# A change to a kernel

A Trainium2 kernel in raw Bass. Each change is traced through the code before it is run; then its result is given, and at the end why.

## The inputs

The reference program's inputs, by name, type and shape:

~~~text
L0_attn_x: float32 [8, 512, 256]
L0_attn_in_proj_w: float32 [256, 1024]
L0_attn_conv_w: float32 [512, 1, 4]
L0_attn_conv_b: float32 [512]
L0_attn_x_proj_w: float32 [512, 160]
L0_attn_dt_proj_w: float32 [128, 512]
L0_attn_dt_proj_b: float32 [512]
L0_attn_out_proj_w: float32 [512, 256]
L0_attn_A_log: float32 [512, 16]
L0_attn_D_param: float32 [512]
L0_ffn_ln1_w: float32 [256]
L0_ffn_ln2_w: float32 [256]
L0_ffn_Wq: float32 [256, 256]
L0_ffn_Wk: float32 [256, 256]
L0_ffn_Wv: float32 [256, 256]
L0_ffn_Wo: float32 [256, 256]
L0_ffn_A: float32 [256, 16]
L0_ffn_B: float32 [16, 1024]
L0_ffn_W_in_base: float32 [1024, 256]
L0_ffn_W_up_base: float32 [1024, 256]
L0_ffn_W_down: float32 [256, 1024]
L1_attn_Wq: float32 [256, 128]
L1_attn_Wk: float32 [256, 128]
L1_attn_Wv: float32 [256, 256]
L1_attn_Wgk1: float32 [256, 16]
L1_attn_Wgk2: float32 [16, 128]
L1_attn_bgk2: float32 [128]
L1_attn_Wg: float32 [256, 256]
L1_attn_g_norm_weight: float32 [64]
L1_attn_Wo: float32 [256, 256]
L1_ffn_router_w: float32 [32, 256]
L1_ffn_gate_w: float32 [32, 96, 256]
L1_ffn_up_w: float32 [32, 96, 256]
L1_ffn_down_w: float32 [32, 256, 96]
~~~

## The kernel

This version passes the check below. Parts that the changes do not touch are left out, as marked.

~~~python
from contextlib import ExitStack
import numpy as np
import concourse.bass as bass
from concourse import mybir
F32 = mybir.dt.float32
BF16 = mybir.dt.bfloat16
ALU = mybir.AluOpType
ACT = mybir.ActivationFunctionType
AX = mybir.AxisListType
P = 128
BATCH, SEQ, HID = 8, 512, 256
NT = SEQ // P
NF = HID // P
INTER, NSTATE, DTRANK, KCONV = 512, 16, 128, 4
NCT = INTER // P
NSSM = DTRANK + 2 * NSTATE
HEADS, HD, RANK, FFN = 16, 16, 16, 1024
# ... lines 18 to 23 left out
NFT = FFN // P
NMT = EXPERTS * EI // P
# ... lines 26 to 31 stand in the diff
    ("ln1", NF), ("ln2", NF),
# ... lines 33 to 56 left out
class Ring:
    def __init__(self, sem, name, banks, jobs):
        self.banks, self.jobs = banks, jobs
        self.index = {key: j for j, (key, _) in enumerate(jobs)}
        self.ready = Signal(sem(name + "_ready"), len(jobs))
        self.freed = {}
        for e in ("act", "dve"):
            n = sum(1 for _, c in jobs if c == e)
# ... lines 65 to 67 left out
        for _, e in jobs:
# ... lines 69 to 90 left out
def rest_jobs():
# ... lines 92 to 101 left out
    for f in range(NFT):
# ... lines 103 to 107 left out
    jobs += [("dS", c, "dve") for c in range(NCHUNK - 1)] + [("AT", t, "dve") for t in range(NT)]
# ... lines 109 to 111 left out
    for f in range(NFT, NWT):
        jobs += [("gate", f, "act"), ("up", f, "dve"), ("share", f, "dve")]
    return [((name, i), e) for name, i, e in jobs]
def scan_jobs():
    jobs = [("T", c, "act") for c in range(NF)] + [("hid", c, "act") for c in range(NCT)]
    jobs += [("gate", c, "act") for c in range(NCT)] + [("ssm", i, "act") for i in range(2)]
# ... lines 118 to 120 left out
def build(nc, counted, x, w, wt, mod_b, wo, g_gk2, g_norm, out):
    with ExitStack() as ctx:
# ... lines 123 to 181 left out
        bcT = sb("bcT", SEQ, parts=2 * NSTATE)
        xn = drive_all[:, 0:NT * HID].rearrange("p (t d) -> p t d", t=NT)
        ssm = decay_all[:, 0:NT * NSSM].rearrange("p (t n) -> p t n", t=NT)
# ... lines 185 to 198 left out
        NSLOT = 3
        wslot = sb("wslot", NSLOT * WT)[:, :].rearrange("p (s n) -> p s n", s=NSLOT)
        R = sb("rest", 20 * SEQ)
# ... lines 202 to 255 left out
        bc_in = [Signal(sem(f"bc_in{i}"), 16 * NSTATE // 4) for i in range(2)]
        pair_used = Signal(sem("pair_used"), NSTATE // 2, primed=True)
        NU = NSTATE // 2 * NCT
# ... lines 259 to 262 left out
        w_in = [Signal(sem(f"w_in{i}"), 16 * len(range(i, NWT, NSLOT))) for i in range(NSLOT)]
# ... lines 264 to 268 left out
        sv = Steps(sem("scan_dve_steps"), "scan_v", counted)
        sp_ = Steps(sem("scan_pool_steps"), "scan_p", counted)
        sa = Steps(sem("scan_act_steps"), "scan_a", counted)
        rv = Steps(sem("rest_dve_steps"), "rest_v", counted)
        rp = Steps(sem("rest_pool_steps"), "rest_p", counted)
        ra = Steps(sem("rest_act_steps"), "rest_a", counted)
        mark = {}
        bc_dram = nc.dram_tensor("bc_dram", [2 * NSTATE, SEQ], F32).ap()
# ... lines 277 to 284 left out
        def _(sp):
            sp.sem_inc(out_stored.sem, out_stored.per)
            sp.dma_start(res[:, :], w).then_inc(weights_in, 16)
            sp.dma_start(modb[:, :], mod_b).then_inc(weights_in, 16)
            sp.dma_start(gk2[:, :], g_gk2).then_inc(weights_in, 16)
            sp.dma_start(gnorm[:, :], g_norm.partition_broadcast(P)).then_inc(weights_in, 16)
# ... lines 291 to 314 stand in the diff
            g = nc.gpsimd
# ... lines 316 to 346 left out
            def power(steps, turn, out_, in_, scale, eps, n):
                s = steps.step(g.tensor_scalar(out_, in_, scale, eps, ALU.mult, ALU.add).then_inc(steps.sem, 1))
# ... lines 349 to 354 stand in the diff
                pool.wait_ge(sv.sem, sv.named(turn, "a_ss"))
                apart(pool)
                s = sp_.step(g.tensor_scalar(a_ss[:, 0:NT], a_ss[:, 0:NT], 1.0 / DTRANK, 1e-6, ALU.mult, ALU.add).then_inc(sp_.sem, 1))
# ... lines 358 to 364 stand in the diff
                    s1 = sp_.step(g.tensor_scalar(dt[:, c], sp_exp[:, c], 1.0, -1.0, ALU.add, ALU.add).then_inc(sp_.sem, 1))
                    pool.wait_ge(sa.sem, sa.named(turn, f"sp_log{c}"))
                    pool.wait_ge(sp_.sem, sp_.at(turn, s1))
                    s = sp_.step(g.tensor_tensor(dt[:, c], sp_log[:, c], dt[:, c], ALU.subtract).then_inc(sp_.sem, 1))
                    pool.wait_ge(sp_.sem, sp_.at(turn, s))
# ... lines 370 to 380 stand in the diff
                        g.tensor_tensor(yacc[:, c], drive[:, slot, 0], drive[:, slot, 1], ALU.add).then_inc(unit_added.sem, 1)
                    else:
# ... lines 383 to 390 stand in the diff
                marked("rs0", s)
                pool.wait_ge(rp.sem, rp.at(turn, s))
                s = rp.step(g.tensor_tensor(rs2[:, :], rs[:, :], rs[:, :], ALU.mult).then_inc(rp.sem, 1))
                pool.wait_ge(rp.sem, rp.at(turn, s))
                s = rp.step(g.tensor_tensor(rs2[:, :], rs2[:, :], mv[:, :, 1], ALU.mult).then_inc(rp.sem, 1))
# ... lines 396 to 409 stand in the diff
                pool.wait_ge(ra.sem, ra.named(turn, "g_log"))
                pool.wait_ge(rp.sem, rp.at(turn, s))
                s = rp.step(g.tensor_tensor(cs, g_log, cs, ALU.subtract).then_inc(rp.sem, 1))
                pool.wait_ge(rp.sem, rp.at(turn, s))
# ... lines 414 to 420 stand in the diff
                    rows = slice(h * GK, (h + 1) * GK)
                    s = rp.step(g.tensor_copy(qbd[rows, :, h, :], gq[rows, :].rearrange("p (c i) -> p c i", c=NCHUNK)).then_inc(rp.sem, 1))
                    pool.wait_ge(rp.sem, rp.at(turn, s))
                    apart(pool)
                marked("qbd", s)
                pool.wait_ge(B.freed_sem(("gg", 1)), B.freed_at(turn, ("gg", 1)))
# ... lines 427 to 446 stand in the diff
            act.sem_inc(A.freed["act"].sem, A.freed["act"].per)
# ... lines 448 to 454 left out
            def empty(ring, turn, key, dst, func=ACT.Copy, src=None, **kw):
                act.wait_ge(ring.ready.sem, ring.filled_at(turn, key))
# ... lines 457 to 475 stand in the diff
                    src = b[:, :].rearrange("p (t n) -> p t n", t=2)[:, :, 0:NSSM]
# ... lines 477 to 498 stand in the diff
                    for n in range(2):
# ... lines 500 to 507 stand in the diff
                    a.activation(xT[:, c], b[:, :], ACT.Identity, scale=ln1[:, c:c + 1])
# ... lines 509 to 515 stand in the diff
                        width = (i // HEADS + 1) * P
# ... lines 517 to 521 left out
                    if i >= 2 and i % 2 == 0:
                        j = i - 2
                        width = (j // HEADS + 1) * P
# ... lines 525 to 542 stand in the diff
                empty(B, turn, ("low", 0), lowT[0:RANK, :], src=lambda b: b[0:RANK, :])
                act.wait_ge(B.ready.sem, B.filled_at(turn, ("gk", 0)))
                b = B.bank(("gk", 0))
                s = ra.step(a.activation(g_abs, b[:, :], ACT.Abs, bias=g_bias).then_inc(ra.sem, 1))
                a.activation(g_relu, b[:, :], ACT.Relu, bias=g_nbias[:, :], scale=-1.0).then_inc(B.freed_sem(("gk", 0)), 1)
                act.wait_ge(ra.sem, ra.at(turn, s))
                s = marked("g_exp", ra.step(a.activation(g_abs, g_abs, ACT.Exp, scale=-1.0).then_inc(ra.sem, 1)))
                empty(B, turn, ("gq", 0), gq)
                empty(B, turn, ("gkey", 0), gkey)
                act.wait_ge(ra.sem, ra.at(turn, s))
                marked("g_log", ra.step(a.activation(g_log, g_abs, ACT.Ln, bias=1.0).then_inc(ra.sem, 1)))
# ... lines 554 to 598 stand in the diff
            for signal in (A.freed["dve"], B.freed["dve"], d_free, xa_free, pair_used, inner_ready):
# ... lines 600 to 614 left out
            def normalise(steps, turn, dst, src, mv_, r, s):
                dve.wait_ge(steps.sem, steps.at(turn, s))
                for t in range(NT):
# ... lines 618 to 630 stand in the diff
                    for k in range(1, KCONV):
# ... lines 632 to 638 stand in the diff
                marked("a_ss", s)
                dve.wait_ge(sp_.sem, sp_.named(turn, "a_rr"))
                dve.wait_ge(A.freed_sem(("ssm", 1)), A.freed_at(turn, ("ssm", 1)))
                s = sv.step(d.tensor_tensor(ssm[:, :, 0:DTRANK], ssm[:, :, 0:DTRANK], bc2(a_ss[:, 0:NT], DTRANK), ALU.mult).then_inc(sv.sem, 1))
# ... lines 643 to 656 stand in the diff
                    if unit >= 2:
                        dve.wait_ge(unit_added.sem, unit_added.at(turn, unit - 1))
# ... lines 659 to 688 stand in the diff
                    s = rv.step(d.tensor_tensor(xb[:, t], xb[:, t], D[i][:, :].rearrange("p (t n) -> p t n", t=2), ALU.add).then_inc(rv.sem, 1))
                dve.wait_ge(rv.sem, rv.at(turn, s))
# ... lines 691 to 696 stand in the diff
                s = normalise(rv, turn, nrm, xa, mv, rs, s)
# ... lines 698 to 702 left out
                dve.wait_ge(rp.sem, rp.named(turn, "rs2"))
# ... lines 704 to 710 stand in the diff
                    d.tensor_copy(kT[:, i], b[:, :]).then_inc(B.freed_sem(("k", i)), 1)
                for i in range(2):
# ... lines 713 to 719 stand in the diff
                    dve.wait_ge(pv_done.sem, pv_done.at(turn, (t + 1) * HEADS))
# ... lines 721 to 726 left out
                for i in range(n + 2):
# ... lines 728 to 733 left out
                    if i >= 2 and i % 2 == 1:
# ... lines 735 to 739 left out
                        b = B.bank(("PT", j))
# ... lines 741 to 756 stand in the diff
                    dve.wait_ge(B.freed_sem(("gate", f)), B.freed_at(turn, ("gate", f)))
                    dve.wait_ge(down_done.sem, down_done.at(turn, f - 1))
                    s = rv.step(d.tensor_tensor(inner[:, f % 2], act_gate[:, f % 2], b[:, :], ALU.mult).then_inc(rv.sem, 1))
# ... lines 760 to 772 stand in the diff
                dve.wait_ge(rv.sem, rv.at(turn, s))
# ... lines 774 to 780 left out
                dve.wait_ge(ra.sem, ra.named(turn, "e_kg"))
# ... lines 782 to 785 left out
                dve.wait_ge(ra.sem, ra.named(turn, "g_dec"))
# ... lines 787 to 793 stand in the diff
                    ins = d.tensor_tensor(state[:, c + 1], b[:, 0:GHV], blockdiag[:, :], ALU.mult)
# ... lines 795 to 800 left out
                for t in range(NT):
# ... lines 802 to 808 stand in the diff
                marked("g_ss", s)
                dve.wait_ge(rp.sem, rp.named(turn, "g_rr"))
                for t in range(NT):
                    dve.wait_ge(B.freed_sem(("GO", t)), B.freed_at(turn, ("GO", t)))
                    s = rv.step(d.tensor_tensor(go[:, t].rearrange("p (h n) -> p h n", h=GH), go[:, t].rearrange("p (h n) -> p h n", h=GH), bc2(g_ss[:, t * GH:(t + 1) * GH], GV), ALU.mult).then_inc(rv.sem, 1))
# ... lines 814 to 820 stand in the diff
# ... lines 821 to 823 left out
# ... lines 824 to 830 stand in the diff
# ... lines 831 to 838 left out
                dve.wait_ge(ra.sem, ra.named(turn, "rt_e"))
# ... lines 840 to 871 left out
# ... lines 872 to 878 stand in the diff
# ... lines 879 to 886 left out
# ... lines 887 to 901 stand in the diff
# ... lines 902 to 929 left out
            def token_product(ring, turn, name, src, weights, width, parts):
                for i in range(2):
                    pe.wait_ge(ring.last_sem((name, i)), ring.last_at(turn, (name, i)))
                    b = ring.bank((name, i))
                    for j in range(2):
                        t = 2 * i + j
                        for c in range(parts):
                            m = t_.matmul(b[:, j * 256:j * 256 + width], src[:, c, t * P:(t + 1) * P], weights[:, c],
# ... lines 938 to 963 stand in the diff
                pe.wait_ge(inner_ready.sem, inner_ready.at(turn, f + 1))
                slot = wslot[:, f % NSLOT]
# ... lines 966 to 969 left out
            def mlp_tile(turn, f, src, extra):
                pe.wait_ge(w_in[f % NSLOT].sem, w_in[f % NSLOT].at(turn, 16 * (f // NSLOT + 1)))
                slot = wslot[:, f % NSLOT]
# ... lines 973 to 975 left out
            def rest_part(turn):
# ... lines 977 to 981 left out
# ... lines 982 to 988 stand in the diff
                for i in range(n + 3):
# ... lines 990 to 1001 left out
                    if i >= 3:
# ... lines 1003 to 1007 left out
                        for k in range(t + 1):
# ... lines 1009 to 1028 stand in the diff
                product(B, turn, ("low", 0), [(g_gk1[:, c], xT[:, c]) for c in range(NF)], rows=RANK)
                pe.wait_ge(B.freed_sem(("low", 0)), B.freed_at(turn, ("low", 0)))
                product(B, turn, ("gk", 0), [(gk2[:, :], lowT[0:RANK, :])])
                product(B, turn, ("gq", 0), [(g_q[:, c], xT[:, c]) for c in range(NF)])
# ... lines 1033 to 1039 stand in the diff
                for c in range(NCHUNK - 1):
                    half = slice((c % 2) * CHUNK, (c % 2 + 1) * CHUNK)
                    product(B, turn, ("dS", c), [(kd_tok[half, c // 2], gv[half, c // 2])], cols=slice(0, GHV))
                pe.wait_ge(rp.sem, rp.named(turn, "qbd"))
                for t in range(NT):
                    pe.wait_ge(B.last_sem(("AT", t)), B.last_at(turn, ("AT", t)))
                    b = B.bank(("AT", t))
                    for j in range(2):
                        c = 2 * t + j
# ... lines 1049 to 1055 stand in the diff
                    pe.wait_ge(B.last_sem(("GO", t)), B.last_at(turn, ("GO", t)))
                    b = B.bank(("GO", t))
                    apart(pe)
                    for j in range(2):
# ... lines 1060 to 1062 left out
                        for h in range(GH):
# ... lines 1064 to 1075 stand in the diff
                pe.wait_ge(B.last_sem(("rt", 0)), B.last_at(turn, ("rt", 0)))
                b = B.bank(("rt", 0))
                for t in range(NT):
                    for c in range(NF):
# ... lines 1080 to 1086 stand in the diff
                for f in range(NFT, NWT + 1):
                    if f < NWT:
                        mlp_tile(turn, f, xT, [])
                        m = f - NFT
# ... lines 1091 to 1102 stand in the diff
def kernel(**inputs):
# ... lines 1104 to 1123 left out
    w = np.concatenate([packed[n] for n, _ in RESIDENT], axis=1)
# ... lines 1125 to 1137 left out
    for _ in range(2):
        nc = _bacc.Bacc("TRN2", target_bir_lowering=False, num_devices=1)
        args = {k: nc.dram_tensor(k, v.shape, mybir.dt.from_np(v.dtype), kind="ExternalInput").ap() for k, v in arrays.items()}
        args["out"] = nc.dram_tensor("out", (BATCH, SEQ, HID), F32, kind="ExternalOutput").ap()
# ... lines 1142 to 1144 left out
~~~

## The check

Each version is built for the chip and then run in the instruction-level simulator with its race detector on. The run must end, and the outputs must be finite and agree with the reference within bounds. A version can fail by a data race, a semaphore race, a deadlock, NaN or inf, wrong values, a read of memory that it has not written, or a refusal by the build. The simulator fills memory that was never written with NaN and refuses most reads of bytes that still belong to an earlier tile. The race detector takes semaphore waits and drains, with what follows from them, as order. Queue order serves between TensorE's matmuls and transposes, except in the row-tile case below; on another engine it does not order a compute instruction's write after an earlier compute instruction's read, whatever the distance. It also counts as data races, when nothing orders them, two engines on one PSUM bank and 32-partition quadrant, reads included; two matmuls from different row tiles of one tiling mode into one bank and quadrant; and two Pool instructions in which different Q7 cores both read or both write the same 16 partitions, the cores being counted from each operand's start partition. A wait on an engine's compute instruction covers its earlier compute instructions. Most reads of SBUF or PSUM bytes last written under another tensor's name are refused, padding included.

## Change 1, to the kernel above

~~~diff
--- before.py
+++ after.py
@@ -26,6 +26,21 @@
 NWT = NFT + NMT
 WT = 2 * NF * P + HID
 MASKED = -3.0e38
+ATT, MLP, MLP_END, GLA, MOE, TURN_END = 22, 152, 202, 204, 240, 372
+AT = {"ln": 3, "in": 8, "conv": 14, "u": 36, "ssm": 42, "dtn": 54, "dt": 68, "units": 100, "out": 336, "end": 346}
+def att(i):
+    return ATT + 1.9 * (i + 1)
+def mlp(f):
+    return MLP + 6 * (f + 1) if f < NFT else MOE + 5.4 * (f - NFT + 1)
+def unit_at(unit):
+    return AT["units"] + (AT["out"] - 6 - AT["units"]) * unit / (NSTATE // 2 * NCT)
+def weave(rest, scan):
+    start = next(scan)
+    for position in rest:
+        while start is not None and start <= position:
+            start = next(scan, None)
+    while start is not None:
+        start = next(scan, None)
 RESIDENT = [
     ("m_in", NF * 2 * INTER), ("m_x", NCT * NSSM), ("m_dt", INTER), ("m_out", NCT * HID),
     ("conv_w", NCT * KCONV), ("conv_b", NCT), ("dt_b", NCT), ("a_log", NCT * NSTATE), ("skip", NCT),
@@ -291,24 +306,32 @@
             sp.dma_start(area(0, SEQ).rearrange("p (c n) -> p c n", c=NF),
                          wo.rearrange("(c p) n -> p c n", p=P)).then_inc(weights_in, 16)
             def scan_in(turn):
+                yield 0
                 sp.wait_ge(xa_free.sem, xa_free.at(turn, 0))
                 sp.dma_start(xa, x[bass.ds(turn, 1)].rearrange("b (t p) d -> p (b t) d", p=P)).then_inc(x_in.sem, 16)
+                yield AT["dtn"] + 3
                 sp.wait_ge(A.freed_sem(("bcT", 0)), A.freed_at(turn, ("bcT", 0)))
                 sp.dma_start(bc_dram, bcT[:, :]).then_inc(bc_out.sem, 16)
                 sp.wait_ge(bc_out.sem, bc_out.at(turn, 16))
                 for pair in range(NSTATE // 2):
+                    yield unit_at(NCT * (pair - 1)) + 4 if pair > 1 else AT["dtn"] + 3
                     sp.wait_ge(pair_used.sem, pair_used.at(turn, pair - 1))
                     rows = bc_dram.rearrange("(g n) t -> g n t", g=2)[:, 2 * pair:2 * pair + 2, :]
                     sp.dma_start(bc[:, pair % 2], rows.partition_broadcast(P)).then_inc(bc_in[pair % 2].sem, 16)
             def rest_io(turn):
                 for f in range(NWT):
+                    yield mlp(f - NSLOT) if f >= NFT + NSLOT or NSLOT <= f < NFT else MLP_END if f >= NFT else 1
                     sp.wait_ge(down_done.sem, down_done.at(turn, f - NSLOT + 1 if f >= NSLOT else max(g for g in range(NWT) if g % NSLOT == f) + 1 - NWT))
                     sp.dma_start(wslot[:, f % NSLOT, :], wt[f]).then_inc(w_in[f % NSLOT].sem, 16)
+                yield TURN_END - 5
                 sp.wait_ge(rv.sem, rv.named(turn, "x_out"))
                 sp.dma_start(out[bass.ds(turn, 1)].rearrange("b (t p) d -> p (b t) d", p=P), xb).then_inc(out_stored.sem, 16)
-            with sp.Fori(0, BATCH) as turn:
-                scan_in(turn)
-                rest_io(turn)
+            for _ in scan_in(0):
+                pass
+            with sp.Fori(0, BATCH - 1) as turn:
+                weave(rest_io(turn), scan_in(turn + 1))
+            for _ in rest_io(BATCH - 1):
+                pass
             sp.wait_ge(out_stored.sem, out_stored.at(BATCH - 1, 16))
         @block.gpsimd
         def _(pool):
@@ -349,6 +372,8 @@
                 pool.wait_ge(steps.sem, steps.at(turn, s))
                 return steps.step(g.tensor_tensor(out_, out_, minus_half[:, 0:n], ALU.pow).then_inc(steps.sem, 1))
             def scan_part(turn):
+                sp_.n = 0
+                yield AT["ln"]
                 pool.wait_ge(sv.sem, sv.named(turn, "a_mv"))
                 apart(pool)
                 marked("a_rs", power(sp_, turn, a_rs[:, :], a_mv[:, :, 1], 1.0, 1e-5, NT))
@@ -358,7 +383,7 @@
                 s = sp_.step(g.tensor_scalar(a_ss[:, NT:3 * NT], a_ss[:, NT:3 * NT], 1.0 / NSTATE, 1e-6, ALU.mult, ALU.add).then_inc(sp_.sem, 1))
                 pool.wait_ge(sp_.sem, sp_.at(turn, s))
                 marked("a_rr", sp_.step(g.tensor_tensor(a_ss[:, :], a_ss[:, :], minus_half[:, 0:3 * NT], ALU.pow).then_inc(sp_.sem, 1)))
-                yield
+                yield AT["dt"]
                 for c in range(NCT):
                     pool.wait_ge(sa.sem, sa.named(turn, f"sp_exp{c}"))
                     apart(pool)
@@ -370,11 +395,12 @@
                     s = sp_.step(g.tensor_tensor(dt[:, c], dt[:, c], sp_exp[:, c], ALU.add).then_inc(sp_.sem, 1))
                     pool.wait_ge(sp_.sem, sp_.at(turn, s))
                     marked(f"dt{c}", sp_.step(g.tensor_tensor(dt[:, c], dt[:, c], sp_relu[:, c], ALU.add).then_inc(sp_.sem, 1)))
-                    yield
+                    yield AT["dt"] + (c + 1) * 5
                 pool.wait_ge(sp_.sem, sp_.at(turn, s + 1))
                 apart(pool)
                 marked("decay_zero", sp_.step(g.memset(decay_all[:, 0:4 * SEQ:SEQ], 0.0).then_inc(sp_.sem, 1)))
                 for unit in range(NU):
+                    yield unit_at(unit) + 4
                     c, slot = unit % NCT, unit % 2
                     pool.wait_ge(unit_done.sem, unit_done.at(turn, unit + 1))
                     if unit < NCT:
@@ -383,8 +409,8 @@
                         s = sp_.step(g.tensor_tensor(drive[:, slot, 0], drive[:, slot, 0], drive[:, slot, 1], ALU.add).then_inc(sp_.sem, 1))
                         pool.wait_ge(sp_.sem, sp_.at(turn, s))
                         g.tensor_tensor(yacc[:, c], yacc[:, c], drive[:, slot, 0], ALU.add).then_inc(unit_added.sem, 1)
-                    yield
             def rest_part(turn):
+                rp.n = 0
                 pool.wait_ge(rv.sem, rv.named(turn, "mv0"))
                 apart(pool)
                 s = power(rp, turn, rs[:, :], mv[:, :, 1], 1.0, 1e-5, NT)
@@ -396,14 +422,14 @@
                 pool.wait_ge(rp.sem, rp.at(turn, s))
                 apart(pool)
                 marked("rs2", power(rp, turn, rs2[:, :], rs2[:, :], 1.0, 1e-6, NT))
-                yield
+                yield MLP_END - 2
                 pool.wait_ge(rv.sem, rv.named(turn, "mv1"))
                 apart(pool)
                 marked("rs1", power(rp, turn, rs[:, :], mv[:, :, 1], 1.0, 1e-5, NT))
                 pool.wait_ge(rv.sem, rv.named(turn, "att_done"))
                 apart(pool)
                 marked("qbd0", rp.step(g.memset(R[:, 11 * SEQ:15 * SEQ], 0.0).then_inc(rp.sem, 1)))
-                yield
+                yield GLA
                 pool.wait_ge(ra.sem, ra.named(turn, "g_exp"))
                 apart(pool)
                 s = rp.step(g.tensor_scalar(cs, g_abs, 1.0, -1.0, ALU.add, ALU.add).then_inc(rp.sem, 1))
@@ -414,7 +440,7 @@
                 s = rp.step(g.tensor_tensor(cs, cs, g_abs, ALU.add).then_inc(rp.sem, 1))
                 pool.wait_ge(rp.sem, rp.at(turn, s))
                 marked("g_soft", rp.step(g.tensor_tensor(g_log, cs, g_relu, ALU.add).then_inc(rp.sem, 1)))
-                yield
+                yield GLA + 1
                 pool.wait_ge(rv.sem, rv.named(turn, "qg"))
                 apart(pool)
                 for h in range(GH):
@@ -427,20 +453,21 @@
                 for t in range(NT):
                     s = rp.step(g.tensor_tensor(gg[:, t].rearrange("p (h n) -> p h n", h=GH), gg[:, t].rearrange("p (h n) -> p h n", h=GH), gnorm[:, :].unsqueeze(1).broadcast_to([P, GH, GV]), ALU.mult).then_inc(rp.sem, 1))
                 marked("gg", s)
-                yield
+                yield GLA + 14
                 pool.wait_ge(rv.sem, rv.named(turn, "g_ss"))
                 apart(pool)
                 marked("g_rr", power(rp, turn, g_ss[:, :], g_ss[:, :], 1.0 / GV, 1e-5, NT * GH))
-                yield
+                yield GLA + 26
                 pool.wait_ge(rv.sem, rv.named(turn, "mv2"))
                 apart(pool)
                 marked("rsm", power(rp, turn, rs[:, :], mv[:, :, 1], 1.0, 1e-5, NT))
-                yield
-            with pool.Fori(0, BATCH) as turn:
-                for _ in scan_part(turn):
-                    pass
-                for _ in rest_part(turn):
-                    pass
+                yield TURN_END
+            for _ in scan_part(0):
+                pass
+            with pool.Fori(0, BATCH - 1) as turn:
+                weave(rest_part(turn), scan_part(turn + 1))
+            for _ in rest_part(BATCH - 1):
+                pass
         @block.scalar
         def _(act):
             a = nc.scalar
@@ -457,19 +484,21 @@
                 b = ring.bank(key)
                 a.activation(dst, b[:, :] if src is None else src(b), func, **kw).then_inc(ring.freed_sem(key), 1)
             def scan_part(turn):
+                sa.n = 0
+                yield AT["in"] + 1
                 for c in range(NF):
                     empty(A, turn, ("T", c), xnT[:, c])
                 for c in range(NCT):
                     empty(A, turn, ("hid", c), hid[:, c, KCONV - 1:])
-                    yield
+                    yield AT["in"] + 2 * c + 2
                 for c in range(NCT):
                     empty(A, turn, ("gate", c), sgate[:, c], ACT.Silu)
-                yield
+                yield AT["u"]
                 for c in range(NCT):
                     act.wait_ge(sv.sem, sv.named(turn, f"conv{c}"))
                     s = sa.step(a.activation(u[:, c], dt[:, c], ACT.Silu, bias=conv_b[:, c:c + 1]).then_inc(sa.sem, 1))
                 marked("u", s)
-                yield
+                yield AT["ssm"] + 1
                 for i in range(2):
                     act.wait_ge(A.ready.sem, A.filled_at(turn, ("ssm", i)))
                     b = A.bank(("ssm", i))
@@ -477,22 +506,25 @@
                     s = sa.step(a.activation(ssm_sq[:, 2 * i:2 * i + 2], src, ACT.Square).then_inc(sa.sem, 1))
                     a.activation(ssm[:, 2 * i:2 * i + 2], src, ACT.Copy).then_inc(A.freed_sem(("ssm", i)), 1)
                 marked("ssm_sq", s)
-                yield
+                yield AT["dtn"] + 1
                 empty(A, turn, ("dtT", 0), dtnT[:, :])
                 empty(A, turn, ("bcT", 0), bcT[:, :], src=lambda b: b[0:2 * NSTATE, :])
                 for c in range(NCT):
+                    if c % 2 == 0:
+                        yield AT["dtn"] + 5 + 2 * c
                     act.wait_ge(A.ready.sem, A.filled_at(turn, ("dtp", c)))
                     b = A.bank(("dtp", c))
                     s = sa.step(a.activation(sp_exp[:, c], b[:, :], ACT.Abs, bias=dt_b[:, c:c + 1]).then_inc(sa.sem, 1))
                     a.activation(sp_relu[:, c], b[:, :], ACT.Relu, bias=dt_b[:, c:c + 1]).then_inc(A.freed_sem(("dtp", c)), 1)
                     act.wait_ge(sa.sem, sa.at(turn, s))
                     marked(f"sp_exp{c}", sa.step(a.activation(sp_exp[:, c], sp_exp[:, c], ACT.Exp, scale=-1.0).then_inc(sa.sem, 1)))
+                yield AT["dtn"] + 12
                 for c in range(NCT):
                     act.wait_ge(sa.sem, sa.at(turn, mark[f"sp_exp{c}"]))
                     marked(f"sp_log{c}", sa.step(a.activation(sp_log[:, c], sp_exp[:, c], ACT.Ln, bias=1.0).then_inc(sa.sem, 1)))
-                yield
                 act.wait_ge(sp_.sem, sp_.named(turn, "decay_zero"))
                 for unit in range(NU):
+                    yield unit_at(unit) - 3
                     pair, c, slot = unit // NCT, unit % NCT, unit % 2
                     if unit >= 2:
                         act.wait_ge(decay_used.sem, decay_used.at(turn, unit - 1))
@@ -500,8 +532,8 @@
                         i = a.activation(decay[:, slot, n, 1:], dt[:, c, 1:], ACT.Exp,
                                          scale=a_neg[:, c, 2 * pair + n:2 * pair + n + 1])
                     i.then_inc(decay_ready.sem, 1)
-                    yield
             def rest_part(turn):
+                ra.n = 0
                 for c in range(NF):
                     act.wait_ge(B.ready.sem, B.filled_at(turn, ("zT", c)))
                     b = B.bank(("zT", c))
@@ -509,7 +541,7 @@
                     a.activation(hT[:, c], b[:, :], ACT.Identity, scale=ln2[:, c:c + 1]).then_inc(B.freed_sem(("zT", c)), 1)
                 for i in range(NQT):
                     empty(B, turn, ("q", i), qT[:, i], scale=HD ** -0.5)
-                yield
+                yield ATT
                 n = NT * HEADS
                 for i in range(n + 2):
                     if i < n:
@@ -525,18 +557,18 @@
                         if j >= NPS:
                             act.wait_ge(pv_done.sem, pv_done.at(turn, j - NPS + 1))
                         empty(B, turn, ("PT", j), probT[:, j % NPS, 0:width], src=lambda b: b[:, 0:width])
-                    yield
+                    yield att(i)
                 for c in range(NF):
                     empty(B, turn, ("oT", c), oT[:, c])
                 empty(B, turn, ("mod", 0), tanhT, ACT.Tanh, src=lambda b: b[0:RANK, :])
-                yield
+                yield MLP
                 for f in range(NFT):
                     act.wait_ge(inner_ready.sem, inner_ready.at(turn, f - 1))
                     act.wait_ge(B.ready.sem, B.filled_at(turn, ("gate", f)))
                     b = B.bank(("gate", f))
                     i = a.activation(act_gate[:, f % 2], b[:, :], ACT.Silu)
                     i.then_inc(B.freed_sem(("gate", f)), 1)
-                    yield
+                    yield mlp(f)
                 for c in range(NF):
                     empty(B, turn, ("nT", c), xT[:, c])
                 act.wait_ge(rv.sem, rv.named(turn, "mv1"))
@@ -554,45 +586,46 @@
                 for i in range(2):
                     empty(B, turn, ("gg", i), gg[:, 2 * i:2 * i + 2], ACT.Silu,
                           src=lambda b: b[:, :].rearrange("p (t n) -> p t n", t=2))
-                yield
+                yield GLA + 6
                 act.wait_ge(rv.sem, rv.named(turn, "cs"))
                 ra.step(a.activation(e_q, cs, ACT.Exp, scale=-1.0 / 16).then_inc(ra.sem, 1))
                 marked("e_kg", ra.step(a.activation(e_kg, cs, ACT.Exp, scale=1.0 / 16).then_inc(ra.sem, 1)))
                 act.wait_ge(rv.sem, rv.named(turn, "cs_rel"))
                 ra.step(a.activation(e_kd, e_kd, ACT.Exp, scale=1.0 / 16).then_inc(ra.sem, 1))
                 marked("g_dec", ra.step(a.activation(g_last[:, :], cs[:, CHUNK - 1:SEQ:CHUNK], ACT.Exp, scale=-1.0 / 16).then_inc(ra.sem, 1)))
-                yield
+                yield GLA + 10
                 empty(B, turn, ("kdT", 0), kd_tok, src=lambda b: b[:, :].rearrange("p (t n) -> p t n", t=NT))
-                yield
+                yield GLA + 12
                 for t in range(NT):
                     act.wait_ge(B.ready.sem, B.filled_at(turn, ("GO", t)))
                     b = B.bank(("GO", t))
                     s = ra.step(a.activation(go_sq[:, t], b[:, 0:GHV], ACT.Square).then_inc(ra.sem, 1))
                     a.activation(go[:, t], b[:, 0:GHV], ACT.Copy).then_inc(B.freed_sem(("GO", t)), 1)
                     marked(f"go_sq{t}", s)
-                    yield
+                    yield GLA + 14 + 3 * t
                 for c in range(NF):
                     empty(B, turn, ("goT", c), goT[:, c])
-                yield
+                yield GLA + 30
                 for c in range(NF):
                     empty(B, turn, ("mT", c), xT[:, c])
-                yield
+                yield MOE - 4
                 act.wait_ge(rv.sem, rv.named(turn, "rt_lm"))
                 marked("rt_e", ra.step(a.activation(rt["e"], rt["lm"], ACT.Exp).then_inc(ra.sem, 1)))
                 empty(B, turn, ("wT", 0), shareT, src=lambda b: b[0:EXPERTS, :])
-                yield
+                yield MOE
                 for f in range(NFT, NWT):
                     act.wait_ge(inner_ready.sem, inner_ready.at(turn, f - 1))
                     act.wait_ge(B.ready.sem, B.filled_at(turn, ("gate", f)))
                     b = B.bank(("gate", f))
                     i = a.activation(act_gate[:, f % 2], b[:, :], ACT.Silu)
                     i.then_inc(B.freed_sem(("gate", f)), 1)
-                    yield
-            with act.Fori(0, BATCH) as turn:
-                for _ in scan_part(turn):
-                    pass
-                for _ in rest_part(turn):
-                    pass
+                    yield mlp(f)
+            for _ in scan_part(0):
+                pass
+            with act.Fori(0, BATCH - 1) as turn:
+                weave(rest_part(turn), scan_part(turn + 1))
+            for _ in rest_part(BATCH - 1):
+                pass
         @block.vector
         def _(dve):
             d = nc.vector
@@ -618,13 +651,15 @@
                     s = steps.step(d.tensor_scalar(dst[:, t], src[:, t], mv_[:, t, 0:1], r[:, t:t + 1], ALU.subtract, ALU.mult).then_inc(steps.sem, 1))
                 return s
             def scan_part(turn):
+                sv.n = 0
+                yield AT["ln"]
                 dve.wait_ge(x_in.sem, x_in.at(turn, 16))
                 s = norm_stats(sv, turn, xa, a_stats, a_mv, "a_mv")
                 dve.wait_ge(sp_.sem, sp_.named(turn, "a_rs"))
                 marked("xn", normalise(sv, turn, xn, xa, a_mv, a_rs, s))
                 z = sv.step(d.memset(hid[:, :, 0:KCONV - 1], 0.0).then_inc(sv.sem, 1))
                 dve.wait_ge(sv.sem, sv.at(turn, z))
-                yield
+                yield AT["conv"]
                 for c in range(NCT):
                     dve.wait_ge(A.freed_sem(("hid", c)), A.freed_at(turn, ("hid", c)))
                     s = sv.step(d.tensor_scalar(dt[:, c], hid[:, c, 0:SEQ], conv_w[:, c, 0:1], None, ALU.mult).then_inc(sv.sem, 1))
@@ -632,7 +667,7 @@
                         dve.wait_ge(sv.sem, sv.at(turn, s))
                         s = sv.step(d.scalar_tensor_tensor(dt[:, c], hid[:, c, k:k + SEQ], conv_w[:, c, k:k + 1], dt[:, c], ALU.mult, ALU.add).then_inc(sv.sem, 1))
                     marked(f"conv{c}", s)
-                    yield
+                    yield AT["conv"] + 4 * (c + 1) if c < NCT - 1 else AT["ssm"] + 2
                 dve.wait_ge(sa.sem, sa.named(turn, "ssm_sq"))
                 sv.step(d.tensor_reduce(a_ss[:, 0:NT], ssm_sq[:, :, 0:DTRANK], AX.X, ALU.add).then_inc(sv.sem, 1))
                 s = sv.step(d.tensor_reduce(a_ss[:, NT:3 * NT].rearrange("p (t g) -> p t g", t=NT), ssm_sq[:, :, DTRANK:].rearrange("p t (g n) -> p t g n", g=2), AX.X, ALU.add).then_inc(sv.sem, 1))
@@ -643,14 +678,15 @@
                 for g in range(2):
                     s = sv.step(d.tensor_tensor(ssm[:, :, DTRANK + g * NSTATE:DTRANK + (g + 1) * NSTATE], ssm[:, :, DTRANK + g * NSTATE:DTRANK + (g + 1) * NSTATE], bc2(a_ss[:, NT + g:3 * NT:2], NSTATE), ALU.mult).then_inc(sv.sem, 1))
                 marked("ssm_n", s)
-                yield
+                yield AT["dt"] + 24
                 for c in range(NCT):
                     dve.wait_ge(sp_.sem, sp_.named(turn, f"dt{c}"))
                     s = sv.step(d.tensor_tensor(dtu[:, c], dt[:, c], u[:, c], ALU.mult).then_inc(sv.sem, 1))
                 dve.wait_ge(sv.sem, sv.at(turn, s))
                 dve.wait_ge(sp_.sem, sp_.named(turn, "decay_zero"))
-                yield
+                yield unit_at(0)
                 for unit in range(NU):
+                    yield unit_at(unit)
                     pair, c, slot = unit // NCT, unit % NCT, unit % 2
                     if c == 0:
                         dve.wait_ge(bc_in[pair % 2].sem, bc_in[pair % 2].at(turn, 16 * (pair // 2 + 1)))
@@ -659,30 +695,32 @@
                     s = sv.step(d.tensor_tensor(drive[:, slot], dtu[:, c].unsqueeze(1).broadcast_to([P, 2, SEQ]), bc[:, pair % 2, 0], ALU.mult).then_inc(sv.sem, 1))
                     dve.wait_ge(sv.sem, sv.at(turn, s))
                     dve.wait_ge(decay_ready.sem, decay_ready.at(turn, unit + 1))
+                    yield unit_at(unit) + 2
                     flat = drive[:, slot].rearrange("p n t -> p (n t)")
                     d.tensor_tensor_scan(flat, decay[:, slot].rearrange("p n t -> p (n t)"), flat, 0.0,
                                          ALU.mult, ALU.add).then_inc(decay_used.sem, 1)
                     dve.wait_ge(decay_used.sem, decay_used.at(turn, unit + 1))
+                    yield unit_at(unit) + 4
                     i = d.tensor_tensor(drive[:, slot], drive[:, slot], bc[:, pair % 2, 1], ALU.mult)
                     i.then_inc(unit_done.sem, 1)
                     if c == NCT - 1:
                         dve.wait_ge(unit_done.sem, unit_done.at(turn, unit + 1))
                         dve.sem_inc(pair_used.sem, 1)
-                    yield
+                yield AT["out"]
                 for c in range(NCT):
                     dve.wait_ge(unit_added.sem, unit_added.at(turn, NU - NCT + c + 1))
                     s = sv.step(d.scalar_tensor_tensor(yacc[:, c], u[:, c], skip[:, c:c + 1], yacc[:, c], ALU.mult, ALU.add).then_inc(sv.sem, 1))
                     dve.wait_ge(sv.sem, sv.at(turn, s))
                     s = sv.step(d.tensor_tensor(yacc[:, c], yacc[:, c], sgate[:, c], ALU.mult).then_inc(sv.sem, 1))
                     marked(f"y{c}", s)
-                yield
+                yield AT["out"] + 2
                 for i in range(2):
                     dve.wait_ge(A.ready.sem, A.filled_at(turn, ("out", i)))
                     b = A.bank(("out", i))
                     t = slice(2 * i, 2 * i + 2)
                     ins = d.tensor_tensor(xa[:, t], xa[:, t], b[:, :].rearrange("p (t n) -> p t n", t=2), ALU.add)
                     ins.then_inc(A.freed_sem(("out", i)), 1)
-                yield
+                yield AT["end"]
             def add_down(turn, use):
                 for i in range(2):
                     t = slice(2 * i, 2 * i + 2)
@@ -691,6 +729,7 @@
                 dve.sem_inc(d_free.sem, 1)
                 return s
             def rest_part(turn):
+                rv.n = 0
                 dve.wait_ge(A.freed_sem(("out", 1)), A.freed_at(turn, ("out", 1)))
                 s = norm_stats(rv, turn, xa, stats, mv, "mv0")
                 dve.wait_ge(rp.sem, rp.named(turn, "rs0"))
@@ -704,7 +743,7 @@
                 for t in range(NT):
                     s = rv.step(d.tensor_scalar(nrm[:, t], nrm[:, t], rs2[:, t:t + 1], None, ALU.mult).then_inc(rv.sem, 1))
                 marked("zn", s)
-                yield
+                yield 2
                 for i in range(NQT):
                     dve.wait_ge(B.ready.sem, B.filled_at(turn, ("k", i)))
                     b = B.bank(("k", i))
@@ -713,7 +752,7 @@
                     dve.wait_ge(B.ready.sem, B.filled_at(turn, ("v", i)))
                     b = B.bank(("v", i))
                     d.tensor_copy(v[:, 2 * i:2 * i + 2], b[:, :].rearrange("p (t n) -> p t n", t=2)).then_inc(B.freed_sem(("v", i)), 1)
-                yield
+                yield ATT
                 n = NT * HEADS
                 def query_tile(t):
                     h = slice(t * HEADS, (t + 1) * HEADS)
@@ -741,16 +780,16 @@
                         d.tensor_copy(probT[:, j % NPS, 0:width], b[:, 0:width]).then_inc(B.freed_sem(("PT", j)), 1)
                     if i >= HEADS + 4 and (i - 4) % HEADS == 0:
                         query_tile((i - 4) // HEADS - 1)
-                    yield
+                    yield att(i)
                 s = query_tile(NT - 1)
                 marked("att_done", s)
-                yield
+                yield MLP - 3
                 dve.wait_ge(B.ready.sem, B.filled_at(turn, ("hA", 0)))
                 b = B.bank(("hA", 0))
                 dve.wait_ge(B.freed_sem(("mod", 0)), B.freed_at(turn, ("mod", 0)))
                 ins = d.scalar_tensor_tensor(gmod, tanhT, 0.1, b[0:RANK, :], ALU.mult, ALU.mult)
                 ins.then_inc(B.freed_sem(("hA", 0)), 1)
-                yield
+                yield MLP
                 for f in range(NFT):
                     dve.wait_ge(B.ready.sem, B.filled_at(turn, ("up", f)))
                     b = B.bank(("up", f))
@@ -760,13 +799,13 @@
                     dve.wait_ge(rv.sem, rv.at(turn, s))
                     dve.sem_inc(B.freed["dve"].sem, 1)
                     dve.sem_inc(inner_ready.sem, 1)
-                    yield
+                    yield mlp(f)
                 dve.wait_ge(down_done.sem, down_done.at(turn, NFT))
                 s = add_down(turn, 0)
                 s = norm_stats(rv, turn, xb, stats, mv, "mv1")
                 dve.wait_ge(rp.sem, rp.named(turn, "rs1"))
                 marked("gn", normalise(rv, turn, nrm, xb, mv, rs, s))
-                yield
+                yield GLA
                 dve.wait_ge(rp.sem, rp.named(turn, "g_soft"))
                 s = rv.step(d.tensor_tensor_scan(cs, chunk_starts[:, :], g_log, 0.0, ALU.mult, ALU.add).then_inc(rv.sem, 1))
                 marked("cs", s)
@@ -787,7 +826,7 @@
                 s = rv.step(d.tensor_tensor(e_kd, gkey, e_kd, ALU.mult).then_inc(rv.sem, 1))
                 marked("kd", s)
                 dve.wait_ge(rv.sem, rv.at(turn, s))
-                yield
+                yield GLA + 10
                 for c in range(NCHUNK - 1):
                     dve.wait_ge(B.ready.sem, B.filled_at(turn, ("dS", c)))
                     b = B.bank(("dS", c))
@@ -802,7 +841,7 @@
                     dve.wait_ge(B.ready.sem, B.filled_at(turn, ("AT", t)))
                     b = B.bank(("AT", t))
                     d.tensor_tensor(at_m[:, t], b[:, 0:GH * CHUNK], tri[:, :], ALU.mult).then_inc(B.freed_sem(("AT", t)), 1)
-                yield
+                yield GLA + 16
                 for t in range(NT):
                     dve.wait_ge(ra.sem, ra.named(turn, f"go_sq{t}"))
                     s = rv.step(d.tensor_reduce(g_ss[:, t * GH:(t + 1) * GH], go_sq[:, t].rearrange("p (h n) -> p h n", h=GH), AX.X, ALU.add).then_inc(rv.sem, 1))
@@ -814,7 +853,7 @@
                 dve.wait_ge(rv.sem, rv.at(turn, s))
                 s = rv.step(d.tensor_tensor(go, go, gg, ALU.mult).then_inc(rv.sem, 1))
                 marked("go", s)
-                yield
+                yield GLA + 28
                 for i in range(2):
                     dve.wait_ge(B.ready.sem, B.filled_at(turn, ("gout", i)))
                     b = B.bank(("gout", i))
@@ -824,7 +863,7 @@
                 s = norm_stats(rv, turn, xb, stats, mv, "mv2")
                 dve.wait_ge(rp.sem, rp.named(turn, "rsm"))
                 marked("mn", normalise(rv, turn, nrm, xb, mv, rs, s))
-                yield
+                yield GLA + 31
                 dve.wait_ge(B.ready.sem, B.filled_at(turn, ("rt", 0)))
                 b = B.bank(("rt", 0))
                 by = lambda ap: ap.rearrange("p (t e) -> p t e", t=NT)
@@ -872,7 +911,7 @@
                 dve.wait_ge(rv.sem, rv.at(turn, s))
                 s = rv.step(d.tensor_tensor(share[2 * EXPERTS:], shareT, share_mid, ALU.subtract).then_inc(rv.sem, 1))
                 marked("share3", s)
-                yield
+                yield MOE
                 for f in range(NFT, NWT):
                     dve.wait_ge(B.ready.sem, B.filled_at(turn, ("up", f)))
                     b = B.bank(("up", f))
@@ -887,15 +926,16 @@
                     dve.wait_ge(rv.sem, rv.at(turn, s))
                     dve.sem_inc(B.freed["dve"].sem, 1)
                     dve.sem_inc(inner_ready.sem, 1)
-                    yield
+                    yield mlp(f)
                 dve.wait_ge(down_done.sem, down_done.at(turn, NWT))
                 marked("x_out", add_down(turn, 1))
-                yield
-            with dve.Fori(0, BATCH) as turn:
-                for _ in scan_part(turn):
-                    pass
-                for _ in rest_part(turn):
-                    pass
+                yield TURN_END
+            for _ in scan_part(0):
+                pass
+            with dve.Fori(0, BATCH - 1) as turn:
+                weave(rest_part(turn), scan_part(turn + 1))
+            for _ in rest_part(BATCH - 1):
+                pass
         @block.tensor
         def _(pe):
             t_ = nc.tensor
@@ -938,26 +978,30 @@
                                           start=(c == 0), stop=(c == parts - 1))
                     filled(ring, m)
             def scan_part(turn):
+                yield AT["in"]
                 pe.wait_ge(sv.sem, sv.named(turn, "xn"))
                 to_features(A, turn, "T", xn)
                 pe.wait_ge(A.freed_sem(("T", 1)), A.freed_at(turn, ("T", 1)))
                 for n in range(2 * NCT):
                     product(A, turn, (("hid", "gate")[n // NCT], n % NCT),
                             [(m_in[:, c, n * P:(n + 1) * P], xnT[:, c]) for c in range(NF)])
-                    yield
+                    yield AT["in"] + 2 * (n + 1) if n < 2 * NCT - 1 else AT["ssm"]
                 pe.wait_ge(sa.sem, sa.named(turn, "u"))
                 token_product(A, turn, "ssm", u, m_x, NSSM, NCT)
-                yield
+                yield AT["dtn"]
                 pe.wait_ge(sv.sem, sv.named(turn, "ssm_n"))
                 transposes(A, turn, ("dtT", 0), [(slice(t * P, (t + 1) * P), ssm[:, t, 0:DTRANK]) for t in range(NT)])
                 transposes(A, turn, ("bcT", 0), [(slice(t * P, (t + 1) * P), ssm[:, t, DTRANK:]) for t in range(NT)])
+                yield AT["dtn"] + 4
                 pe.wait_ge(A.freed_sem(("dtT", 0)), A.freed_at(turn, ("dtT", 0)))
                 for c in range(NCT):
+                    if c == 2:
+                        yield AT["dtn"] + 8
                     product(A, turn, ("dtp", c), [(m_dt[:, c * P:(c + 1) * P], dtnT[:, :])])
-                yield
+                yield AT["out"]
                 pe.wait_ge(sv.sem, sv.named(turn, f"y{NCT - 1}"))
                 token_product(A, turn, "out", yacc, m_out, HID, NCT)
-                yield
+                yield AT["end"]
             def down(turn, f, use, first, last):
                 if first:
                     pe.wait_ge(d_free.sem, d_free.at(turn, use))
@@ -982,7 +1026,7 @@
                 for i in range(NQT):
                     product(B, turn, ("k", i), [(wk[:, c, i * P:(i + 1) * P], xT[:, c]) for c in range(NF)])
                 token_product(B, turn, "v", xT, wv, HID, NF)
-                yield
+                yield ATT
                 pe.wait_ge(B.freed_sem(("q", NQT - 1)), B.freed_at(turn, ("q", NQT - 1)))
                 pe.wait_ge(B.freed_sem(("v", 1)), B.freed_at(turn, ("v", 1)))
                 n = NT * HEADS
@@ -1009,20 +1053,20 @@
                             m = t_.matmul(D[t % 2][:, h * HD:(h + 1) * HD], probT[:, j % NPS, k * P:(k + 1) * P],
                                           v[:, k, h * HD:(h + 1) * HD], start=(k == 0), stop=(k == t))
                         m.then_inc(pv_done.sem, 1)
-                    yield
+                    yield att(i)
                 pe.wait_ge(rv.sem, rv.named(turn, "att_done"))
                 to_features(B, turn, "oT", o_tok)
                 pe.wait_ge(B.freed_sem(("oT", 1)), B.freed_at(turn, ("oT", 1)))
                 product(B, turn, ("mod", 0), [(wo_a[:, c], oT[:, c]) for c in range(NF)], rows=RANK)
                 product(B, turn, ("hA", 0), [(mod_a[:, c], hT[:, c]) for c in range(NF)], rows=RANK)
-                yield
+                yield MLP
                 pe.wait_ge(B.freed_sem(("hA", 0)), B.freed_at(turn, ("hA", 0)))
                 for f in range(NFT + 1):
                     if f < NFT:
                         mlp_tile(turn, f, hT, [(modb[:, f * P:(f + 1) * P], gmod)])
                     if f:
                         down(turn, f - 1, NT, f == 1, f == NFT)
-                    yield
+                    yield mlp(f)
                 pe.wait_ge(rv.sem, rv.named(turn, "gn"))
                 to_features(B, turn, "nT", nrm)
                 pe.wait_ge(B.freed_sem(("nT", 1)), B.freed_at(turn, ("nT", 1)))
@@ -1033,7 +1077,7 @@
                 product(B, turn, ("gkey", 0), [(g_k[:, c], xT[:, c]) for c in range(NF)])
                 token_product(B, turn, "gv", xT, g_v, GHV, NF)
                 token_product(B, turn, "gg", xT, g_g, GHV, NF)
-                yield
+                yield GLA + 4
                 pe.wait_ge(rv.sem, rv.named(turn, "kd"))
                 transposes(B, turn, ("kdT", 0), [(slice(t * P, (t + 1) * P), e_kd[:, t * P:(t + 1) * P]) for t in range(NT)])
                 pe.wait_ge(B.freed_sem(("kdT", 0)), B.freed_at(turn, ("kdT", 0)))
@@ -1049,7 +1093,7 @@
                         m = t_.matmul(b[j * CHUNK:(j + 1) * CHUNK, 0:GH * CHUNK], kg[:, c * CHUNK:(c + 1) * CHUNK],
                                       qbd[:, c].rearrange("p h i -> p (h i)"), start=True, stop=True)
                     filled(B, m)
-                yield
+                yield GLA + 13
                 pe.wait_ge(rv.sem, rv.named(turn, "states"))
                 for t in range(NT):
                     pe.wait_ge(B.freed_sem(("AT", t)), B.freed_at(turn, ("AT", t)))
@@ -1064,12 +1108,12 @@
                             m = t_.matmul(b[half, h * GV:(h + 1) * GV], at_m[half, t, h * CHUNK:(h + 1) * CHUNK],
                                           gv[half, t, h * GV:(h + 1) * GV], start=(c == 0), stop=(c == 0 or h == GH - 1))
                     filled(B, m)
-                    yield
+                    yield GLA + 14 + 3 * t
                 pe.wait_ge(rv.sem, rv.named(turn, "go"))
                 to_features(B, turn, "goT", go)
                 pe.wait_ge(B.freed_sem(("goT", 1)), B.freed_at(turn, ("goT", 1)))
                 token_product(B, turn, "gout", goT, g_o, HID, NF)
-                yield
+                yield GLA + 30
                 pe.wait_ge(rv.sem, rv.named(turn, "mn"))
                 to_features(B, turn, "mT", nrm)
                 pe.wait_ge(B.freed_sem(("mT", 1)), B.freed_at(turn, ("mT", 1)))
@@ -1080,7 +1124,7 @@
                         m = t_.matmul(b[:, t * EXPERTS:(t + 1) * EXPERTS], xT[:, c, t * P:(t + 1) * P], router[:, c],
                                       start=(c == 0), stop=(c == NF - 1))
                 filled(B, m)
-                yield
+                yield MOE - 3
                 pe.wait_ge(rv.sem, rv.named(turn, "share"))
                 transposes(B, turn, ("wT", 0), [(slice(t * P, (t + 1) * P), rt["sel"][:, t * EXPERTS:(t + 1) * EXPERTS]) for t in range(NT)])
                 pe.wait_ge(rv.sem, rv.named(turn, "share3"))
@@ -1091,12 +1135,13 @@
                         product(B, turn, ("share", f), [(select[:, m * P:(m + 1) * P], share)])
                     if f > NFT:
                         down(turn, f - 1, NT + 1, f == NFT + 1, f == NWT)
-                    yield
-            with pe.Fori(0, BATCH) as turn:
-                for _ in scan_part(turn):
-                    pass
-                for _ in rest_part(turn):
-                    pass
+                    yield mlp(f)
+            for _ in scan_part(0):
+                pass
+            with pe.Fori(0, BATCH - 1) as turn:
+                weave(rest_part(turn), scan_part(turn + 1))
+            for _ in rest_part(BATCH - 1):
+                pass
         for s in (sv, sp_, sa, rv, rp, ra):
             mark[s.name] = s.n
     return mark
~~~

### Trace

1. Hunks in order.
- Constants: adds `ATT, MLP, ...`, `AT`, `att`, `mlp`, `unit_at` and `weave`; all act while tracing only.
- sync: `scan_in` and `rest_io` become generators. Turn 0's scan comes first, then `weave(rest_io(turn), scan_in(turn + 1))` seven times, then the last rest. Touches `xa`, `bcT`, `bc_dram`, `bc`, `wslot`, `xb`.
- gpsimd, scalar, vector, tensor: the same peel. `sp_.n`, `sa.n`, `sv.n`, `rp.n`, `ra.n`, `rv.n` are reset to 0. Yields carry positions, some move, and a unit on vector is split in three. PSUM rings A and B, `D`, and the Signals are touched only through order.
- No instruction, operand, shape or buffer changes. Order alone changes.

2. Step counts. `scan_part` is now traced twice per engine. Would the second trace number its steps from the end of the first? `sv.n = 0`, `sp_.n = 0` and `sa.n = 0` run at the first `next`, before any step, and the rest parts reset theirs too. Both traces give each mark the same number, and `mark[s.name] = s.n` ends at one turn's count. `s`, `b`, `c`, `i` are locals of each generator. Ring positions come from `index[key]`, so `filled_at(turn + 1, key)` keeps no trace order.

3. Trip counts. Scans: turn 0, then `turn + 1` = 1..7. Rests: 0..6, then 7. Each batch is done once per part. `weave` drains a scan left over after `rest` ends, so no chunk is lost.

4. `xa`. On sync, the first rest yield is 1, so `yield 0`'s chunk comes next: wait `xa_free.at(turn+1, 0)`, then load. It stands before the weight loads for f = 0, 1, 2. Could `xa_free` depend on those weights? Vector's first rest chunk reads `xa` for `mv0` and `nrm`; the release stands in left-out lines. No printed read of `xa` by the rest comes after that chunk. Weights are first used in `mlp_tile`, after attention. No printed cycle arises.

5. Same-engine write after read, now that scan(t+1) follows scan(t) closely.
- `xn` lies on `drive_all`. Vector waited `unit_added.at(turn, NU - NCT + c + 1)`, which follows Pool's reads and `unit_done`.
- `ssm` lies on `decay_all`. ScalarE writes it after `A.ready`, which follows PE's wait on `xn`. Vector by then has waited `decay_used` for every unit.
- `dt` is read by ScalarE's decay Exp. Vector waited `decay_ready` for all 32 before the next conv.
- `sgate` and `yacc`: vector's reads of `sgate` precede the next `xn`, which PE waits for before gate. PE's read of `yacc` precedes `A.ready` of "out", which vector waits for before the next `a_mv`, on which Pool waits.
- `bc_dram` and `bcT`: vector waited `bc_in` for the loads. The next `bcT` follows `ssm_n`, and sync waits for it to be freed.
- `bc` is rewritten after `pair_used.at(turn, pair - 1)`.
All close by semaphore chains rather than by queue distance.

6. Rest(t) beside scan(t+1). The printed names differ: `a_mv`/`mv`, `a_rs`/`rs`, `a_ss`/`g_ss`, `xnT`/`xT`, `xa`/`xb`, rings A/B, counters s*/r*. The bank lists and most buffer definitions are left out, so an overlap cannot be read off. Pool scan ops start at partition 0. The `qbd` copies at other starts have a wait and `apart(pool)` before and after each. Row-tiled PE work is in B, scan products are in A.

7. Deadlock, start. Vector yields 2, then 22 after the k and v copies, then emits ln (3) and convs 14, 18, 22. These need PE's T and hid: PE's first rest position is 22, which emits chunks 8..22, all eight products. ScalarE's first is also 22 and emits T, hid and gate (9..16). Pool's first rest yield is 200, so after `rs2` it runs ln at once. No partner is behind a later rest chunk.

8. Attention. u is at 36 (ScalarE), ssm 42 (PE), 43 (ScalarE), 44 (vector), dtn 54 (PE), 55 (ScalarE). PE's dtp are at 58 and 62, ScalarE empties at 59 and 63. Each producer is earlier than its consumer, and all three engines use the same `att(i)`. ScalarE at 66 waits `decay_zero`, which Pool reaches from `sp_exp` and `sp_log` alone. `query_tile` at i needs head i-5, which PE does at i-2.

9. Pool at 200. NU = 32, spacing 7.1875. Pool emits unit 13 (197.4) before `rs1`. Does vector emit unit 13's product before waiting for `rs1`? Its start 197.4 ≤ `mlp(7)` = 200, and the `mv1` chunk comes after. Closed.

10. Pool at 205. Unit 14 (204.6) comes before `qbd`. Vector's unit-14 product (204.6) misses 204 and lands after the chunk ending 214. That chunk's printed waits are `g_soft`, `cs`-side ScalarE marks and its own steps; `g_soft` is before unit 14 on Pool. Vector then issues the product before waiting for dS or AT, which frees Pool for `qbd` and PE for AT. No cycle.

11. GLA end. ScalarE's unit 17 (219.2) stands after GO 1 and needs `decay_used` 16, units 0..15; vector issued unit 15 at 214. Unit 18 (226.4) needs units 0..16; unit 16's scan is at 217.1, emitted at 220 before the `go_sq` waits. Pool's unit 15 precedes `g_rr` and was fed at 214. Unit 17 on Pool precedes `rsm`; vector issues its product at 232, before `mv2`. Unit 18 on vector needs units 0..16 added: 16 is after `g_rr` at 230. All met.

12. sync. Pair 2 (132.75) stands before weight 3 (158) and needs unit 3 (125.6). Pair 3 (161.5) stands before weight 4 (164) and needs unit 7 (154.3), which vector issues after MLP f = 0, slot 0. Pair 4 (190.25) stands before weight 8 and needs unit 11, after f = 5 (188), loaded at 170. Pair 6 (247.75) stands before f = 12 and needs unit 19, after f = 8. Pair 7 (276.5) stands before f = 17 and needs unit 23, after f = 13. Every needed slot is loaded earlier.

13. Odd value: PE's first MLP loop yields `mlp(8)` = 245.4 for f = 8, beyond `MLP_END`. PE has no scan chunk between 62 and 336, so nothing moves. At 336, "out" waits `y3`; vector reaches it at the same `mlp(f)`, and Pool, past `TURN_END`, runs its adds freely.

14. Output: `xb` is stored at 367 after `x_out`; the last bc chunk (276.5) is earlier. The final wait on `out_stored` is unchanged.

15. Weighing. No failure follows from printed lines. The riskiest new access is the early load into `xa` for turn+1, closed by `xa_free.at(turn+1, 0)`, and the tightest order is Pool's unit 14 before `qbd`, closed by vector's product at 214. The remaining doubt is in unseen buffer and bank layout. The forecast is that it will pass.

Verdict before the run: it passes the check (chance of passing: 79 in 100).

### Result

The version passed the check.

## Why change 1 passed

A near version deadlocked:

~~~text
DeadlockException: Deadlock detected!
simulate(): machine quiescent with 6 timeline(s) still parked — deadlock:
  Core 0: DVE waits for PL, PL waits for DVE.
  The program has branches, so an instruction said to be still to come may never run.
  Core 0: DVE is stuck at I-3336 (RegisterAlu, just before kernel.py:648): scan_pool_steps (Sem130) is 50 and must be >= 52. PL I-631 (TensorScalarPtr, kernel.py:370) would add 1, but comes 9 instructions after I-612, where PL is stuck; 49 more instructions would add to it.
[cut]
~~~

From that version to this one (the hunks that bear on the fault; 10 others are left out):

~~~diff
--- before.py
+++ after.py
@@ -422,5 +423,5 @@
                 apart(pool)
                 marked("rs2", power(rp, turn, rs2[:, :], rs2[:, :], 1.0, 1e-6, NT))
-                yield 1
+                yield MLP_END - 2
                 pool.wait_ge(rv.sem, rv.named(turn, "mv1"))
                 apart(pool)
~~~

The order could most easily break on Pool, between `rs2` of batch t and the next batch's `a_rs`. Until the rest ends, `weave` runs a scan chunk only if its start is at or below the position the rest just yielded. Pool's scan starts at `AT["ln"]` = 3. With `yield MLP_END - 2` (200) after `rs2`, that chunk runs before Pool waits for `mv1`. Vector yields 22 after the k and v copies, then runs its own `ln` chunk and waits for `a_rs`, which Pool supplies.

The near version had `yield 1` there. Since 3 is above 1, Pool went straight on to the `mv1` wait. Vector produces `mv1` only after attention and the MLP, which stand behind its `a_rs` wait.

The message fits. One turn makes 5 + 16 + 1 + 28 = 50 `sp_` steps, and `a_rs` is the second of the next, so 52. The TensorScalarPtr that would add 1 is the `tensor_scalar` in `power`, nine instructions beyond the stuck one. That the stuck Pool instruction is the `mv1` wait is likely; the message does not name it. Rule, from the code: each engine issues in traced order, so no wait may precede a chunk whose result the producer of that wait needs first. The other edits of the near diff were not run separately.

On a chip. No chip run of this version is shown, and a pass in the simulator leaves that open.

The trace in hindsight. The forecast was right. Step 7 decided it: "Pool's first rest yield is 200, so after `rs2` it runs ln at once" is the very line the near version lacked.

One false step of reasoning. Step 8: "which Pool reaches from `sp_exp` and `sp_log` alone". Pool's earlier chunk also waits for `a_mv` and `a_ss`; vector issues `a_ss` at 44, ahead of ScalarE's 66, so the conclusion stands.

Step 11 also has a wrong number: unit 16's scan is at 217.0 (100 + 16 × 7.1875 + 2), not 217.1; it is still emitted at 220, so nothing moves. The spacing 7.1875, the other figures for units 13 to 18 and the pair positions recount correctly. Steps 4, 6 and 10 lean on left-out lines: the release of `xa_free`, the buffer and bank layout, and vector's GLA chunk. The pass settles those doubts for the simulator's check only.

To carry over. When parts of two iterations are woven on several in-order engines by position numbers, compare, at each yield, the next scan chunk's start with that position. Then check that no engine meets a late wait before issuing a chunk whose result the producer of that wait needs first.
